# A change to a kernel

A Trainium2 kernel in raw Bass. Each change is traced through the code before it is run; then its result is given, and at the end why.

## The inputs

From the reference program:

~~~python
kernel_name = 'mk_seq_postln_d1_jaxref_r8_17b564'
~~~

The reference program's inputs, by name, type and shape:

~~~text
L0_attn_x: float32 [16, 512, 128]
L0_attn_Wz: float32 [128, 256]
L0_attn_Win: float32 [128, 648]
L0_attn_Wzg: float32 [256, 512]
L0_attn_Wout: float32 [512, 128]
L0_attn_dt_bias: float32 [8]
L0_attn_A_log: float32 [8]
L0_attn_D_param: float32 [8]
L0_ffn_P_w: float32 [64, 128]
L0_ffn_U1: float32 [12, 64]
L0_ffn_U2: float32 [12, 64]
L0_ffn_U3: float32 [12, 64]
L0_ffn_W1: float32 [12, 512, 128]
L0_ffn_W2: float32 [12, 128, 512]
L0_ffn_b2: float32 [12, 128]
~~~

## The kernel

This version passes the check below. Parts that the changes do not touch are left out, as marked.

~~~python
from contextlib import ExitStack
import numpy as np
import concourse.bass as bass
from concourse import mybir
F32 = mybir.dt.float32
F32R = mybir.dt.float32r
I32 = mybir.dt.int32
U32 = mybir.dt.uint32
ALU = mybir.AluOpType
ACT = mybir.ActivationFunctionType
AX = mybir.AxisListType
P = 128
D = 128
NB, T = 16, 512
NC = T // P
H, HD, NS = 8, 64, 64
NQ = H // 2
# ... lines 18 to 20 left out
E, TOPK = 12, 3
HID = 512
NH = HID // P
NG = E * D // T
EG = E // NG
# ... lines 26 to 28 left out
LN_EPS = 1e-5
# ... lines 30 to 39 left out
MIX_USE = {u[0]: n for n, u in enumerate(MIX_USES)}
# ... lines 41 to 44 left out
START_BANK = {(0, f"zg{q}"): q for q in range(4)}
# ... lines 46 to 48 left out
START_FREE = {(0, f"zg{q}"): ("Xd", 0, q + 1) for q in range(4)}
START_FREE.update({(0, "X2"): ("silu", 0, 1), (0, "X3"): ("silu", 0, 2), (0, "lg"): ("silu", 1, 2), (1, "X2"): ("Xd", 1, 1), (1, "X3"): ("silu", 1, 1), (1, "BC"): ("zg", 0, 1),
                   (1, "dtB"): ("zg", 0, 2), (1, "z0"): ("zg", 0, 3), (1, "z1"): ("zg", 0, 4),
                   (1, "X0"): ("BC", 1, 1), (1, "X1"): ("dt_raw", 1, 1)})
NX = 2
class Batch:
    def __init__(self, reg, off):
        self.reg, self.off = reg, off
    def prev(self):
        return Batch(self.reg, self.off - 1)
    def index(self):
        if self.reg is None:
            return self.off
        return self.reg + self.off if self.off else self.reg
# ... lines 63 to 66 left out
def layer_program(nc, x, Wz, Win, Wzg, Wout, dt_bias, A_log, D_param, P_w, U1T, U2T, U3T, W1T, W2T, b2, out):
    ctx = ExitStack()
    with ctx:
        def sb(name, shape, dt=F32):
            return ctx.enter_context(nc.sbuf_tensor(name, shape, dt))
        sb("before_lines", [P, 32])
        w1_hi, w1_lo = sb("w1_hi", [P, E, HID], F32R), sb("w1_lo", [P, E, HID], F32R)
        w2_hi, w2_lo = sb("w2_hi", [P, NH, E * D], F32R), sb("w2_lo", [P, NH, E * D], F32R)
# ... lines 75 to 78 left out
        wout = sb("wout", [P, NQ, D])
        b2_tab = sb("b2_tab", [P, NC, D], F32R)
        ident = sb("ident", [P, P])
        ident_c = ident[:, :].unsqueeze(1).to_broadcast([P, NC, P])
        strict_r = sb("strict_r", [P, P], F32R)
        x_in = sb("x_in", [P, NC, D])
        xT = sb("xT", [P, T])
        halves_at = nc.sbuf_base
        xT_hi, xT_lo = sb("xT_hi", [P, T], F32R), sb("xT_lo", [P, T], F32R)
        S_wide = nc.alloc_sbuf_tensor_at("S_wide", [P, 2, 2, NQ * HD], F32, offset=halves_at)
        BT, CT = sb("BT", [P, T]), sb("CT", [P, T])
# ... lines 90 to 93 left out
        Wt = sb("Wt", [P, 2, 2 * T])
        S, St = sb("S", [P, NC - 1, NQ * HD]), sb("St", [P, NQ * HD])
        S_last = S[:, 1:NC - 1, :]
        S_pad = [S_wide[:, 0], S_wide[:, 1], S_last]
        pw, ut = S[0:P_w.shape[0], 0, 0:D], S[0:P_w.shape[0], 0, D:2 * D]
        ctd = sb("ctd", [P, 2, T - P])
        dA_t, cum_t = sb("dA_t", [P, P]), sb("cum_t", [P, P])
        seg_b = [sb(f"seg_b{n}", [P, T]) for n in range(2)]
        zg = sb("zg", [P, NQ, T])
        dt_s = sb("dt_s", [P, 6, NC * H])
        silu = Wt[:, 0, :].rearrange("p (k t) -> p k t", k=NK)
        strict = zg[:, 0, 0:P]
        Xde = Wt[:, :, :].rearrange("p a b -> p (a b)")[:, 0:(NC - 1) * DI].rearrange("p (c n) -> p c n", c=NC - 1)
        rows, bias_rows = sb("rows", [P, P]), sb("bias_rows", [P, 2, P], F32R)
        row_b = [sb(f"row_b{n}", [P, T]) for n in range(2)]
        dw_dram = nc.dram_tensor("dw_rows", (E, T), F32, kind="Internal").ap()
        dA_dram = nc.dram_tensor("dA_rows", (H, T), F32, kind="Internal").ap()
        cum_dram = nc.dram_tensor("cum_rows", (H, T), F32, kind="Internal").ap()
        fbuf = sb("fbuf", [P, 4, T])
        x1 = fbuf[:, 0, :].rearrange("p (c d) -> p c d", c=NC)
        x1T = fbuf[:, 1, :]
        acc = sb("acc", [P, NC, D])
        acc_odd = sb("acc_odd", [P, D])
        wide = [fbuf[:, 2, :], fbuf[:, 3, :]]
        sp_hi, sp_lo = sb("sp_hi", [P, NH, T], F32R), sb("sp_lo", [P, NH, T], F32R)
# ... lines 119 to 123 left out
        dw2_new, dw2 = sb("dw2_new", [P, NC, E]), sb("dw2", [P, NC, E])
        dwpad = sb("dwpad", [P, 2, P], F32R)
        dw1_cols = dwpad[:, 0, 0:E * NC].bitcast(F32)
        dw3_cols = dwpad[:, :, B2ROW:B2ROW + 3 * NX2 * E].rearrange("p x (q c e) -> p q x c e", q=3, c=NX2)
        dw3 = fbuf[:, 3, T // 2:T // 2 + NC * E].rearrange("p (c e) -> p c e", c=NC)
        dw3_x = dw3.rearrange("p (x c) e -> p x c e", c=NX2)
        st6, mv, nrm = sb("st6", [P, NC, 6]), sb("mv", [P, NC, 2]), sb("nrm", [P, 6, NC])
        delta, a_rows = sb("delta", [P, NC, H]), sb("a_rows", [P, H, NC])
        a = a_rows[:, :, :].rearrange("p h c -> p c h")
        a_parts, a_sums = sb("a_parts", [P, 2, NC, H], F32R), sb("a_sums", [P, 2, NC, H])
        a_hi, a_lo = a_parts[:, 0], a_parts[:, 1]
# ... lines 135 to 140 stand in the diff
        bias_b, neg_a, d_b = sb("bias_b", [P, H]), sb("neg_a", [P, H]), sb("d_b", [P, H])
        xb = [ctx.enter_context(nc.psum_tensor(f"mix_bank{n}", [P, T], F32)) for n in range(NX)]
        hb = [ctx.enter_context(nc.psum_tensor(f"exp_bank{n}", [P, T], F32)) for n in range(NH)]
        rb = ctx.enter_context(nc.psum_tensor("turn_bank", [P, T], F32))
        unit = ctx.enter_context(nc.psum_tensor("unit_bank", [P, T], F32))
        prods = {}
        def product(name, n, step=1, start=0, less=0):
            prods[name] = Product(ctx.enter_context(nc.semaphore(name)), name, n, step, start, less)
        for name, n in dict(
            ps_xT=1, xT=1, xT_lo=1, ps_dtB=1, dt_raw=1, dt_v=15, dt_s=2, dt_q=1, a_split=1, ps_BC=1, BC=1,
            ps_z=NK, tanh=NK, silu=NK, silu_hi=NK, silu_lo=NK, ps_X=NC, Xd=NC, ps_zg=NQ, zg=NQ,
            ps_dA=1, dA=1, ecum=1, ps_G=1, Gm=1, ps_ends=1, end_sum=1, ends=1, end_dt=1, Xde=NC - 1,
            ps_st=2, state=NC - 2, st_tmp=NC - 2, ctd=NQ, scan=H, G_dt=H, W=H,
            ps_yw=NQ, ps_ys=NQ, gated=NQ, ps_out=1, v=1,
            ln1_v=7, ln1_s=2, x1=1, ps_x1T=1, x1T=1, ps_lg=1, lg=1, rt_v=8, rt_s=1, dw=1, ps_dwT=1, dwT=1, dw3T=1, dw3=2,
            ps_h=E - 1, ps_h_full=NH, gelu=NH,
            gelu_hi=NH, gelu_lo=NH // 2, gelu_lo_v=NH // 2, ps_b2=1, acc=1,
            ps_y=NC * NG, comb=NC * (E + 1), ln2_v=7, ln2_s=2, o=1,
        ).items():
            product(name, n)
        product("G_skip", H, 1, 1)
        product("S_zero", 1, 1, 1)
        product("S_full", 1, 1, 1)
# ... lines 164 to 171 stand in the diff
        product("x_in", 1, 16)
        product("stored", 1, 16)
        product("dw_out", 1, 16)
        product("rates_out", 2, 16)
        for n in range(2):
            product(f"row_in{n}", E // 2, 16, less=2 - n)
            product(f"seg_in{n}", H // 2, 16, 1)
            product(f"ctd_in{n}", NQ, 16)
# ... lines 180 to 186 stand in the diff
            v = (b.off - p.start) * p.n * p.step + ((p.n if k is None else k) - p.less) * p.step
            seen = waited.setdefault(id(eng), {})
            if (b.reg is None and v <= 0) or seen.get(name, -10**9) >= v:
                return
            seen[name] = v
            eng.wait_ge(p.sem, v if b.reg is None else b.reg * (p.n * p.step) + v)
            if eng is SP:
                alone(SP)
        def alone(eng):
            eng.nop(nofuse=True)
        def sig(name, ins):
            p = prods[name]
            p.done += 1
            ins.then_inc(p.sem, p.step)
        def link(eng, name, b, ins, count):
            count[0] += 1
            sig(name, ins)
            wait(eng, name, b, count[0])
        def mm3(ps, pairs, start=True, stop=True, before=lambda j: None, onto=False):
            last = None
            n = len(pairs)
            for j, (s_hi, s_lo, m_hi, m_lo) in enumerate(pairs):
                before(j)
                nc.tensor.matmul(ps, s_hi, m_hi, start=start and j == 0, stop=False, skip_group_check=onto)
                nc.tensor.matmul(ps, s_hi, m_lo, start=False, stop=False, skip_group_check=onto)
                last = nc.tensor.matmul(ps, s_lo, m_hi, start=False, stop=stop and j == n - 1, skip_group_check=onto)
            return last
# ... lines 214 to 216 left out
        def mix_bank(b, use):
            if (b.off, use) in START_BANK:
                if (b.off, use) in START_FREE:
                    name, off, k = START_FREE[b.off, use]
                    wait(nc.tensor, name, Batch(None, off), k)
                return bank_of(use, b)
            n, before = mix_number(b.off, use), None
            for i in range(max(b.off - 1, 0), b.off + 1):
                for u in MIX_USES if i else MIX_FIRST:
                    if (i, u[0]) == (b.off, use):
                        break
                    if mix_number(i, u[0]) == n and (i, u[0]) not in START_BANK and not (i < 2 and u[0] == "dwT"):
                        before = u, Batch(None, i)
# ... lines 230 to 233 left out
        def last_batch(b):
            return b.reg is None and b.off == NB - 1
        def hidden(b):
            return (2, 3, 0, 1) if last_batch(b) else range(NH)
        def first(b):
            return b.reg is None and b.off == 0
        def bank_of(use, b):
            if (b.off, use) in START_BANK:
                return (hb + [rb] + xb)[START_BANK[b.off, use]]
            return xb[mix_number(b.off, use)]
        tok = lambda c: slice(c * P, (c + 1) * P)
        PE, DVE, AC, PO, SP = nc.tensor, nc.vector, nc.scalar, nc.gpsimd, nc.sync
# ... lines 246 to 249 left out
        def round_rest(n, src, hi, lo):
            DVE.tensor_copy(hi, src).then_inc(sems["chain"], 1)
            DVE.wait_ge(sems["chain"], n)
            DVE.tensor_tensor(lo, src, hi.bitcast(F32), ALU.subtract).then_inc(sems["cast"], 1)
        def setup(eng):
            if eng is SP:
# ... lines 256 to 259 left out
                SP.dma_start(neg_a[:, :], A_log.partition_broadcast(P)).then_inc(sems["decay_par"], 16)
                SP.dma_start(d_b[:, :], D_param.partition_broadcast(P)).then_inc(sems["decay_par"], 16)
                SP.dma_start(st_wzg, Wzg.rearrange("(k p) n -> p k n", p=P)).then_inc(sems["wzg"], 16)
                SP.wait_ge(sems["pad"], 5)
                SP.dma_start(dA_dram.rearrange("h (c t) -> (h c) t", t=P), cum_t[0:H * NC, :]).then_inc(sems["zero"], 16)
                SP.dma_start(pw, P_w[:, :]).then_inc(sems["small"], 16)
                for r, u in enumerate((U1T, U2T, U3T)):
                    SP.dma_start(ut[:, r * E:(r + 1) * E], u[:, :]).then_inc(sems["small"], 16)
                load_w(SP, range(RING))
                SP.dma_start(acc[:, :, :], x_rows(Batch(None, 1))).then_inc(sems["x_first"], 16)
            if eng is PO:
                PO.memset(ident[:, :], 0.0).then_inc(sems["ident"], 1)
# ... lines 272 to 277 stand in the diff
                PO.memset(BT[:, :], 0.0).then_inc(sems["pad"], 1)
                PO.memset(cum_t[:, :], 0.0).then_inc(sems["pad"], 1)
                for m in (one[:, :], strict):
                    PO.memset(m, 1.0).then_inc(sems["masks"], 1)
                PO.memset(dwpad[:, :, :].bitcast(F32), 0.0).then_inc(sems["masks"], 1)
                PO.iota(iota_i[:, :], pattern=[[1, E]], base=0, channel_multiplier=0).then_inc(sems["masks"], 1)
                PO.wait_ge(sems["masks"], 4)
                PO.affine_select(out=strict, in_=strict, compare_op=ALU.is_gt, fill=0.0, base=0,
                                 pattern=[[-1, P]], channel_multiplier=1).then_inc(sems["masks"], 1)
            if eng is DVE:
                DVE.wait_ge(sems["win"], 16)
                DVE.wait_ge(sems["pad"], 1)
# ... lines 290 to 292 left out
            if eng is PE:
                PE.wait_ge(sems["ident"], 2)
            if eng is AC:
                AC.preload_act_table_set(LOG_EXP)
                AC.wait_ge(sems["pad"], 5)
        def setup_z(eng):
# ... lines 299 to 302 left out
            if eng is PE:
                PE.wait_ge(sems["cast"], 1)
                PE.wait_ge(sems["wbdt"], 2)
        def setup_masks(eng):
            if eng is DVE:
                DVE.wait_ge(sems["masks"], 5)
                DVE.wait_ge(sems["ident"], 2)
                DVE.tensor_copy(strict_r[:, :], strict)
                DVE.tensor_copy(one_r[:, :], one[:, :]).then_inc(sems["cast"], 1)
                DVE.tensor_copy(iota_e[:, :], iota_i[:, :]).then_inc(sems["cast"], 1)
                DVE.tensor_copy(unit[:, :].rearrange("p (c t) -> p c t", c=NC), ident_c).then_inc(sems["cast"], 1)
                DVE.wait_ge(sems["decay_par"], 48)
        def setup_zg(eng):
# ... lines 316 to 318 left out
            if eng is DVE:
                DVE.wait_ge(sems["wzg_hi"], 1)
                DVE.scalar_tensor_tensor(wzg_lo[:, :, :], st_wzg, 0.5, wzg_hi[:, :, :].bitcast(F32),
                                         ALU.mult, ALU.subtract).then_inc(sems["cast"], 1)
                DVE.wait_ge(sems["cast"], NCAST)
# ... lines 324 to 327 left out
        late_stage = [acc[:, :, :].rearrange("p c d -> p (c d)"), x_in[:, :, :].rearrange("p c d -> p (c d)"),
                      seg_b[0][:, :], seg_b[1][:, :], x1T]
        def w_tile(k):
            if k < E:
                return W1T[:, k, :], w1_hi[:, k, :], w1_lo[:, k, :]
            kc, g = divmod(k - E, NG)
            cols = slice(g * T, (g + 1) * T)
            return W2T[kc * P:(kc + 1) * P, cols], w2_hi[:, kc, cols], w2_lo[:, kc, cols]
# ... lines 336 to 360 left out
        def split_w(eng, ks):
            for k in ks:
                _, hi, lo = w_tile(k)
                at, landed, n = w_stage(k)
                if k < NHP:
                    if eng is DVE:
                        DVE.wait_ge(landed, n)
                        DVE.tensor_copy(hi, at).then_inc(sems["w_hi_v"], 1)
                        DVE.wait_ge(sems["w_hi_v"], k + 1)
                elif eng is AC:
                    AC.wait_ge(landed, n)
                    AC.copy(hi, at).then_inc(sems["w_hi"], 1)
                if eng is (DVE if on_dve(k) else PO):
                    if k >= NHP:
                        eng.wait_ge(sems["w_hi"], k - NHP + 1)
                    eng.tensor_tensor(lo, at, hi.bitcast(F32), ALU.subtract).then_inc(sems["w_lo1" if on_dve(k) else "w_lo0"], 1)
        def load_b2(eng):
            if eng is PO:
                wait(PO, "state", Batch(None, 0))
                PO.memset(St[:, :], 0.0).then_inc(sems["b2_zero"], 1)
            if eng is SP:
                SP.wait_ge(sems["b2_zero"], 1)
                for part in range(3):
                    for c in range(NX2):
                        at = B2ROW + (part * NX2 + c) * E
                        SP.dma_start(St[at:at + E, c * D:(c + 1) * D], b2[:, :]).then_inc(sems["b2_in"], 16)
        def split_b2():
            lo = slice(B2LO, P)
# ... lines 389 to 394 left out
            DVE.tensor_tensor(St[lo, :], St[lo, :], both(lo)[:, 0].bitcast(F32), ALU.subtract).then_inc(sems["b2_cut"], 1)
# ... lines 396 to 399 left out
        def first_weights_ready(eng, k=N1 - 1):
# ... lines 401 to 408 left out
        def neg_a_ready(eng):
            if eng is AC:
                AC.wait_ge(sems["decay_par"], 48)
                AC.activation(neg_a[:, :], neg_a[:, :], ACT.Exp).then_inc(sems["alog"], 1)
            if eng is DVE:
                DVE.wait_ge(sems["alog"], 1)
                DVE.tensor_scalar(neg_a[:, :], neg_a[:, :], -1.0, None, ALU.mult).then_inc(sems["neg_a"], 1)
            if eng in (PO, DVE):
                eng.wait_ge(sems["neg_a"], 1)
        def router_product(eng):
            if eng is PE:
                PE.wait_ge(sems["small"], 16 * 4)
                PE.wait_ge(sems["pad"], 5)
                wait(PE, "Xd", Batch(None, 0), 1)
                PE.matmul(hb[0][:, 0:NR * E], pw, ut[:, 0:NR * E], start=True, stop=True).then_inc(sems["ps_r"], 1)
            if eng is DVE:
                DVE.wait_ge(sems["ps_r"], 1)
                DVE.tensor_copy(router[:, :], hb[0][:, 0:NR * E]).then_inc(sems["router"], 1)
        def mix_x(eng, b, early=False, parts=(0, 1)):
# ... lines 428 to 466 left out
        def mix_step(eng, b, on=PO, table=True, parts=(0, 1)):
# ... lines 468 to 535 left out
        def mix_z(eng, b, ks=range(NK)):
# ... lines 537 to 550 left out
        def mix_silu_split(eng, b, on=PO, ks=range(NK)):
            for k in ks:
                if eng is AC:
                    wait(AC, "silu", b, k + 1)
                    wait(AC, "ps_y", b.prev().prev())
# ... lines 556 to 560 left out
        def mix_X(eng, b, cs, on=DVE):
# ... lines 562 to 569 left out
        def mix_zg(eng, b, ns=range(NQ)):
            for q in ns:
# ... lines 572 to 576 left out
                if eng is AC:
                    wait(AC, "ps_zg", b, q + 1)
                    wait(AC, "ps_out", b.prev())
                    sig("zg", AC.copy(zg[:, q, :], bank_of(f"zg{q}", b)[:, :]))
        R1 = slice(0, H * NC)
        def mix_rates(eng, b, start=True):
# ... lines 583 to 746 left out
        def mix_decay(eng, b, h):
# ... lines 748 to 765 left out
            if eng is PO:
                wait(PO, "scan", b, h + 1)
                wait(PO, "G_dt" if first(b) else "G_skip", b, h + 1)
                sig("W", PO.tensor_tensor(W, W, Gh[h % 2][:, :, :].rearrange("p c t -> p (c t)"), ALU.mult))
        def mix_from_start(eng, b, q):
            if eng is DVE:
                wait(DVE, f"ctd_in{q % 2}", b, 2 * (q // 2 + 1))
                wait(DVE, "BC", b)
                sig("ctd", DVE.tensor_tensor(ctd[:, q % 2, :], ctd[:, q % 2, :], CT[:, P:T], ALU.mult))
        def skip_tables(eng):
            if eng is PO:
                PO.wait_ge(sems["decay_par"], 48)
                for n in range(2):
                    PO.tensor_tensor(row_b[n][:, :].rearrange("p (h t) -> p h t", h=NC),
                                     ident_c,
                                     d_b[:, n * NC:(n + 1) * NC].unsqueeze(2).to_broadcast([P, NC, P]),
                                     ALU.mult).then_inc(sems["diag"], 1)
        def mix_y_skip(eng, b, q):
            if eng is PE:
# ... lines 785 to 787 left out
                for c in range(NC):
                    for j in range(2):
                        h = 2 * q + j
                        PE.matmul(ps[j * HD:(j + 1) * HD, tok(c)], Xd[:, c, h * HD:(h + 1) * HD],
                                  row_b[h // NC][:, tok(h % NC)], start=(c == 0), stop=False)
        def mix_y_within(b, q, opens):
            ps = mix_bank(b, f"y{q}") if opens else bank_of(f"y{q}", b)
            wait(PE, "W", b, 2 * q + 2)
            for c in range(NC):
                for j in range(2):
                    h = 2 * q + j
                    at = j * T + c * P
                    last = PE.matmul(ps[j * HD:(j + 1) * HD, tok(c)], Xd[:, c, h * HD:(h + 1) * HD],
                                     Wt[:, q % 2, at:at + P], start=False, stop=not opens and c == NC - 1)
            sig("ps_yw", last)
        def mix_y_carried(b, q, opens):
# ... lines 804 to 810 left out
            for c in range(1, NC):
                for j in range(2):
                    n = slice(j * NS, (j + 1) * NS) if first(b) else slice(0, P)
                    state = (S[n, c - 1] if first(b) else S_pad[c - 1][:, j])[:, q * HD:(q + 1) * HD]
                    last = PE.matmul(ps[j * HD:(j + 1) * HD, tok(c)], state,
# ... lines 816 to 825 left out
        def mix_y(eng, b, q):
            if eng is SP and q + 2 < NQ:
                start_row(b, q + 2)
            if eng is DVE:
                wait(DVE, "ps_yw", b, q + 1)
                wait(DVE, "ps_ys", b, q + 1)
                wait(DVE, "zg", b, q + 1)
                sig("gated", DVE.tensor_tensor(zg[:, q, :], bank_of(f"y{q}", b)[:, :], zg[:, q, :], ALU.mult))
        def mix_out(eng, b):
            if eng is PE:
                ps = mix_bank(b, "out")
                for q in range(NQ):
                    wait(PE, "gated", b, q + 1)
                    for c in range(NC):
                        last = PE.matmul(ps[:, tok(c)], zg[:, q, tok(c)], wout[:, q, :], start=(q == 0 and c == 0),
                                         stop=(q == NQ - 1 and c == NC - 1))
                sig("ps_out", last)
            if eng is DVE:
                wait(DVE, "ps_out", b)
                wait(DVE, "x_in", b)
                sig("v", DVE.tensor_tensor(x_in[:, :, :], bank_of("out", b)[:, :].rearrange("p (c d) -> p c d", c=NC),
                                           x_in[:, :, :], ALU.add))
        def norm_stats(eng, b, pre, src, cs=range(NC)):
            veps, lnv, r0 = (nrm[:, k, cs[0]:cs[-1] + 1] for k in range(3))
            if eng is DVE:
                n = [0]
                for c in cs:
                    last = DVE.bn_stats(st6[:, c, :], src[:, c, :])
                link(DVE, pre + "_v", b, last, n)
                alone(DVE)
                for c in cs:
                    last = DVE.bn_aggr(mv[:, c, :], st6[:, c, :])
                link(DVE, pre + "_v", b, last, n)
                sig(pre + "_v", DVE.tensor_scalar(veps, mv[:, cs[0]:cs[-1] + 1, 1], LN_EPS, None, ALU.add))
# ... lines 860 to 867 stand in the diff
            veps, lnv, r0, t0, t1, rstd = (nrm[:, k, cs[0]:cs[-1] + 1] for k in range(6))
            if eng is DVE:
# ... lines 870 to 877 stand in the diff
                for c in cs:
                    last = DVE.tensor_scalar(dst[:, c, :], src[:, c, :], mv[:, c, 0:1], rstd[:, c - cs[0]:c - cs[0] + 1],
                                             ALU.subtract, ALU.mult)
                sig(done, last)
                wait(DVE, done, b)
        def route_norm(eng, b):
            route_stats(eng, b)
            route_scale(eng, b)
        def route_stats(eng, b, table=True):
            if eng is DVE:
                wait(DVE, "v", b)
            norm_stats(eng, b, "ln1", x_in)
            if eng is AC and table:
                AC.preload_act_table_set(LOG_EXP)
            norm_root(eng, b, "ln1")
        def route_scale(eng, b):
            norm_apply(eng, b, "ln1", x_in, x1, "x1", lambda: wait(DVE, "acc", b.prev()))
        def route_transpose(eng, b):
            if eng is PE:
                wait(PE, "x1", b)
                wait(PE, "acc", b.prev())
                for c in range(NC):
                    last = PE.transpose(rb[:, tok(c)], x1[:, c, :], ident[:, :])
                sig("ps_x1T", last)
            if eng is AC:
                wait(AC, "ps_x1T", b)
                wait(AC, "ps_lg", b.prev())
                sig("x1T", AC.copy(x1T, rb[:, :]))
        def route_logits(eng, b, on=AC):
            if eng is PE:
                wait(PE, "x1T", b)
                ps = mix_bank(b, "lg")
                for c in range(NC):
                    last = PE.matmul(ps[:, c * P:c * P + NR * E], x1T[:, tok(c)], router[:, :], start=True, stop=True)
                sig("ps_lg", last)
            if eng is on:
# ... lines 914 to 917 left out
                sig("lg", (AC.copy if on is AC else DVE.tensor_copy)(lg[:, :, :].rearrange("p (c r) e -> p c (r e)", c=NC),
                                  bank_of("lg", b)[:, :].rearrange("p (c n) -> p c n", c=NC)[:, :, 0:NR * E]))
        def route_weights(eng, b):
            NGR = NC * NR
            wide3 = [P, NGR, E]
            if eng is DVE:
# ... lines 924 to 929 left out
                link(DVE, "rt_v", b, last, n)
# ... lines 931 to 933 left out
                link(DVE, "rt_v", b, last, n)
                link(DVE, "rt_v", b, DVE.tensor_tensor(lg[:, :, :], lg[:, :, :], mx[:, :, 0:1].to_broadcast(wide3),
                                                       ALU.subtract), n)
# ... lines 937 to 939 left out
                link(DVE, "rt_v", b, last, n)
                link(DVE, "rt_v", b, DVE.tensor_tensor(hot[:, 0], hot[:, 0], hot[:, 1], ALU.add), n)
                link(DVE, "rt_v", b, DVE.tensor_tensor(hot[:, 0], hot[:, 0], hot[:, 2], ALU.add), n)
                wait(DVE, "rt_s", b)
                link(DVE, "rt_v", b, DVE.tensor_tensor(lg[:, :, :], lg[:, :, :], hot[:, 0], ALU.mult), n)
                link(DVE, "rt_v", b, DVE.tensor_reduce(ssum[:, :], lg[:, :, :], AX.X, ALU.add), n)
# ... lines 946 to 950 left out
                for r, dst in ((2, dw3), (0, dw1_cols.rearrange("p (e c) -> p c e", c=NC)), (1, dw2_new[:, :, :])):
                    last = DVE.tensor_tensor(dst, lv[:, :, r, :], rv[:, :, r:r + 1].to_broadcast([P, NC, E]), ALU.mult)
# ... lines 953 to 960 left out
                sig("dwr", DVE.tensor_tensor(dw3_cols[:, 1].bitcast(F32), dw3_x, dw3_cols[:, 0].bitcast(F32), ALU.subtract))
# ... lines 962 to 965 left out
        def spread_weight(eng, b, e):
            if eng is PE:
                PE.wait_ge(sems["dw0"], 1)
                if e < 2:
                    wait(PE, "zg", Batch(None, 1), e + 2)
                else:
                    wait(PE, "scan", b)
                for c in range(NC):
                    last = PE.transpose(spread_bank[e][:, tok(c)], dw1_cols[:, e * NC + c:e * NC + c + 1].to_broadcast([P, P]), ident[:, :])
                last.then_inc(sems["spread"], 1)
            if eng is AC:
                AC.wait_ge(sems["spread"], e + 1)
                AC.copy(wide[0], spread_bank[e][:, :]).then_inc(sems["weight0"], 1)
        def weigh_hidden(b, hcs):
            DVE.wait_ge(sems["weight0"], 1)
            wait(DVE, "ps_h", b, 1)
            for hc in hcs:
                DVE.tensor_tensor(hb[hc][:, :], hb[hc][:, :], wide[0], ALU.mult).then_inc(sems["scaled"], 1)
        def weigh_input(b, e):
            DVE.wait_ge(sems["spread"], e + 1)
            wait(DVE, "dwr", b)
            if e == 2:
                DVE.wait_ge(sems["scaled"], NH)
            ins = DVE.tensor_tensor(wide[e % 2], spread_bank[e][:, :], x1T, ALU.mult)
# ... lines 990 to 993 left out
        def first_split(eng, b, e):
            at, src = (e + 2) % NH, wide[1] if e else rb[:, :]
            if eng is AC:
# ... lines 997 to 999 left out
                sig("xw_hi", AC.copy(sp_hi[:, at, :], src))
            if eng is DVE:
                wait(DVE, "xw_hi", b, e + 2)
                sig("xw_lo", DVE.tensor_tensor(sp_lo[:, at, :], src, sp_hi[:, at, :].bitcast(F32), ALU.subtract))
        def route_rows(eng, b):
            if eng is PE:
# ... lines 1006 to 1010 left out
                ps = mix_bank(b, "dwT") if first(b) else mix_bank(Batch(b.reg, b.off + 1), "dwT")
                alone(PE)
                for n in range(2):
                    last = PE.transpose(ps[:, tok(n)], dwpad[:, n, :].bitcast(F32), ident[:, :])
                sig("ps_dwT", last)
            if eng is AC:
                wait(AC, "ps_dwT", b)
                wait(AC, "dw_out", b.prev())
                sig("dwT", AC.copy(rows[0:E * NC, :], bank_of("dwT", b)[0:E * NC, 0:P]))
                wait(AC, "ps_b2", b.prev())
                sig("dw3T", AC.copy(bias_rows[:, :, :], bank_of("dwT", b)[:, 0:2 * P].rearrange("p (x t) -> p x t", x=2)))
# ... lines 1022 to 1033 left out
        def expert_row(eng, b, e):
            if eng is DVE and first(b) and e == 2:
                weigh_input(b, e)
            elif eng is DVE:
# ... lines 1038 to 1042 left out
                sig("xw", DVE.tensor_tensor(wide[e % 2], rb[:, :], row_b[e % 2][:, :], ALU.mult))
# ... lines 1044 to 1046 left out
        def in_halves(b, e):
            if last_batch(b) and e == 0:
                return xT_hi[:, :], xT_lo[:, :]
            return sp_hi[:, (e + 2) % NH, :], sp_lo[:, (e + 2) % NH, :]
        def expert_split(eng, b, e, parts=(0, 1)):
            hi, lo = in_halves(b, e)
            early = slice(0, (NC - 1) * P)
            pieces = ((1, early), (2, tok(NC - 1))) if e == 0 else ((e + 2, slice(0, T)),)
            for k, (n, cols) in enumerate(pieces):
                if k not in parts:
                    continue
                if eng is AC:
                    wait(AC, "xw", b, e + 1)
                    if last_batch(b) and e == 0:
                        wait(AC, "ps_X", b)
                    else:
                        wait(AC, "ps_y", b.prev(), (NC - 1) * NG if cols == early else None)
                    if e >= 4:
                        wait(AC, "ps_h", b, e - 3)
                    elif e >= 2 and (b.reg is not None or b.off < NB - 1):
                        wait(AC, "ps_zg", Batch(b.reg, b.off + 1))
                    sig("xw_hi", AC.copy(hi[:, cols], wide[e % 2][:, cols]))
                on = DVE if first(b) and e in LO_E else PO
                if eng is on:
                    wait(on, "xw_hi", b, n)
                    sig("xw_lo", on.tensor_tensor(lo[:, cols], wide[e % 2][:, cols], hi[:, cols].bitcast(F32),
                                                  ALU.subtract))
        def expert_in(eng, b, e):
            if eng is PE:
                hi, lo = in_halves(b, e)
                wait(PE, "xw_lo", b, e + 2)
                for hc in hidden(b) if e == E - 1 else range(NH):
                    if e == 0:
                        m = NC * NG - NH + hc
                        wait(PE, "comb", b.prev(), m // NG * (E + 1) + (m % NG + 1) * EG)
                    if first(b) and e == 0:
                        wait(PE, *(("Xd", Batch(None, 1), 3), ("Xd", Batch(None, 1), 3), ("Xd", Batch(None, 1), 4), ("lg", b))[hc])
                    if first(b) and e == 1:
                        PE.wait_ge(sems["scaled"], hc + 1)
                    w = slice(hc * P, (hc + 1) * P)
                    last = mm3(hb[hc][:, :], [(w1_hi[:, e, w], w1_lo[:, e, w], hi, lo)],
                               start=(e == 0), stop=(e == E - 1 or first(b) and e == 0), onto=first(b) and e > 0)
                    if e == E - 1:
                        sig("ps_h_full", last)
                if e < E - 1:
                    sig("ps_h", last)
# ... lines 1093 to 1104 stand in the diff
                        wait(AC, "xw_hi", b)
                        wait(AC, "xw_lo", b)
# ... lines 1107 to 1116 stand in the diff
                        wait(DVE, "gelu_hi", b, i + 1)
                        sig("gelu_lo_v", DVE.tensor_tensor(*lo))
# ... lines 1119 to 1124 stand in the diff
                wait(PE, "xw", b)
                for n in range(2):
                    cols = slice(n * NX2 * D, (n + 1) * NX2 * D)
                    last = PE.matmul(rb[:, cols], bias_rows[:, n, :],
                                     b2_tab[:, n * NX2:(n + 1) * NX2, :].rearrange("p c d -> p (c d)"), start=True, stop=True)
                sig("ps_b2", last)
            if eng is DVE:
                wait(DVE, "ps_b2", b)
                wait(DVE, "stored", b.prev())
                DVE.tensor_copy(dw2[:, :, :], dw2_new[:, :, :])
                sig("acc", DVE.tensor_tensor(acc[:, :, :], rb[:, :].rearrange("p (c d) -> p c d", c=NC), x1, ALU.add))
                wait(DVE, "acc", b)
        def expert_out(eng, b, c, gs=range(NG)):
# ... lines 1138 to 1144 stand in the diff
                        before = m - NH
                        wait(PE, "comb", b, before // NG * per + (before % NG + 1) * EG)
                    w = slice(g * T, (g + 1) * T)
                    def gelu_ready(k):
                        if m == 0:
                            wait(PE, ("gelu_lo", "gelu_lo_v")[k % 2], b, k // 2 + 1)
                    sig("ps_y", mm3(hb[hidden(b)[m % NH]][:, :],
                                    [(sp_hi[:, k, tok(c)], sp_lo[:, k, tok(c)], w2_hi[:, k, w], w2_lo[:, k, w])
                                     for k in hidden(b)], before=gelu_ready))
                if eng is DVE:
                    wait(DVE, "ps_y", b, m + 1)
                    for s in range(EG):
                        e = g * EG + s
                        n = c * per + e
                        ps, w, dst = hb[hidden(b)[m % NH]][:, s * D:(s + 1) * D], dw2[:, c, e:e + 1], (acc[:, c, :], acc_odd[:, :])[e % 2]
                        if e >= 2:
                            wait(DVE, "comb", b, n - 1)
                        if e == 1:
                            sig("comb", DVE.tensor_scalar(dst, ps, w, None, ALU.mult))
                        else:
                            sig("comb", DVE.scalar_tensor_tensor(dst, ps, w, dst, ALU.mult, ALU.add))
            if eng is DVE and NG - 1 in gs:
                wait(DVE, "comb", b, (c + 1) * per - 1)
                sig("comb", DVE.tensor_tensor(acc[:, c, :], acc[:, c, :], acc_odd[:, :], ALU.add))
                wait(DVE, "comb", b, (c + 1) * per)
        def expert_norm_stats(eng, b):
            if eng is DVE:
                wait(DVE, "comb", b)
            norm_stats(eng, b, "ln2", acc)
        def expert_norm(eng, b):
            norm_apply(eng, b, "ln2", acc, acc, "o", lambda: None)
            store(eng, b)
        def store(eng, b):
            if eng is SP:
                wait(SP, "o", b)
                sig("stored", SP.dma_start(out_rows(b), acc[:, :, :]))
        def store_end(eng, b, pre, cs):
            if eng is SP:
                wait(SP, pre + "_o", b)
                cs = slice(cs[0], cs[-1] + 1)
                sig(pre + "_stored", SP.dma_start(out_rows(b)[:, cs, :], acc[:, cs, :]))
# ... lines 1186 to 1191 left out
        def body(eng, b, front_next, norm_before=True):
            p, nxt = b.prev(), Batch(b.reg, b.off + 1)
# ... lines 1194 to 1200 left out
            elif eng is PE:
# ... lines 1202 to 1205 left out
            if norm_before:
# ... lines 1207 to 1211 left out
                norm_root(eng, p.prev(), "ln2")
# ... lines 1213 to 1216 left out
            if not norm_before and eng is AC:
                wait(AC, "xw", p, 3)
                AC.copy(unit[:, :].rearrange("p (c t) -> p c t", c=NC), ident_c).then_inc(sems["unit"], 1)
# ... lines 1220 to 1342 left out
        def start_pe(b, nxt):
# ... lines 1344 to 1350 left out
            PE.wait_ge(sems["cast"], 3)
# ... lines 1352 to 1356 left out
            PE.wait_ge(sems["masks"], 5)
            PE.wait_ge(sems["cast"], 4)
# ... lines 1359 to 1366 left out
            PE.wait_ge(sems["router"], 1)
            PE.wait_ge(sems["cast"], NCAST)
# ... lines 1369 to 1404 left out
        def start_dve(b, nxt):
# ... lines 1406 to 1414 left out
            DVE.wait_ge(sems["zero"], 16)
# ... lines 1416 to 1534 left out
        def start_sp(b, nxt):
            load_w(SP, range(RING, RING + 2))
            SP.wait_ge(sems["zero"], 16)
# ... lines 1538 to 1566 left out
        def mixture_alone(eng, b):
            ahead = [4]
            expert_split(eng, b, 1)
            expert_in(eng, b, 0)
            expert_prep(eng, b, 2)
            expert_in(eng, b, 1)
            expert_prep(eng, b, 3)
            experts(eng, b, [2, 3], ahead)
            expert_norm_stats(eng, b.prev())
            if eng is AC:
                AC.preload_act_table_set(LOG_EXP)
            norm_root(eng, b.prev(), "ln2")
# ... lines 1579 to 1602 stand in the diff
            first_two = Batch(None, 0), Batch(None, 1)
            if eng is PE:
                start_pe(*first_two)
            elif eng is DVE:
                start_dve(*first_two)
            elif eng is AC:
                start_act(*first_two)
            elif eng is PO:
                start_pool(*first_two)
            else:
                start_sp(*first_two)
            body(eng, Batch(None, 1), True, norm_before=False)
            for i in range(2, NB - 1):
                body(eng, Batch(None, i), True)
            body(eng, Batch(None, NB - 1), False)
# ... lines 1618 to 1623 stand in the diff
        @block.sync
        def _(eng):
            program(SP)
        @block.tensor
        def _(eng):
            program(PE)
        @block.vector
        def _(eng):
# ... lines 1632 to 1638 left out
        for p in prods.values():
            written = 1 if p.name.startswith("end") and p.start else 3 if p.name != "x_in" else 2
            count = p.done + p.less
            assert count % p.n == 0 and count // p.n >= written, (p.name, p.done, p.n)
def kernel(L0_attn_x, L0_attn_Wz, L0_attn_Win, L0_attn_Wzg, L0_attn_Wout, L0_attn_dt_bias, L0_attn_A_log,
# ... lines 1644 to 1648 left out
    arrays = dict(
        x=lay(L0_attn_x), Wz=lay(L0_attn_Wz), Win=lay(L0_attn_Win), Wzg=lay(L0_attn_Wzg), Wout=lay(L0_attn_Wout),
        dt_bias=lay(L0_attn_dt_bias), A_log=lay(L0_attn_A_log), D_param=lay(L0_attn_D_param), P_w=lay(L0_ffn_P_w),
        U1T=lay(np.asarray(L0_ffn_U1).T), U2T=lay(np.asarray(L0_ffn_U2).T), U3T=lay(np.asarray(L0_ffn_U3).T),
# ... lines 1653 to 1658 left out
    res = nc.dram_tensor("result", (NB, T, D), F32, kind="ExternalOutput").ap()
# ... lines 1660 to 1662 left out
~~~

## The check

Each version is built for the chip and then run in the instruction-level simulator with its race detector on. The run must end, and the outputs must be finite and agree with the reference within bounds. A version can fail by a data race, a semaphore race, a deadlock, NaN or inf, wrong values, a read of memory that it has not written, or a refusal by the build. The simulator fills memory that was never written with NaN and refuses most reads of bytes that still belong to an earlier tile. The race detector takes semaphore waits and drains, with what follows from them, as order. Queue order serves between TensorE's matmuls and transposes, except in the row-tile case below; on another engine it does not order a compute instruction's write after an earlier compute instruction's read, whatever the distance. It also counts as data races, when nothing orders them, two engines on one PSUM bank and 32-partition quadrant, reads included; two matmuls from different row tiles of one tiling mode into one bank and quadrant; and two Pool instructions in which different Q7 cores both read or both write the same 16 partitions, the cores being counted from each operand's start partition. A wait on an engine's compute instruction covers its earlier compute instructions. Most reads of SBUF or PSUM bytes last written under another tensor's name are refused, padding included.

## Change 1, to the kernel above

~~~diff
--- before.py
+++ after.py
@@ -135,6 +135,7 @@
         ends = sb("ends", [P, (NC - 1) * H])
         total = sb("total", [P, NC * NQ])
         wbdt = sb("wbdt", [P, NS + H])
+        eps = sb("eps", [P, 1])
         one, one_r = sb("one", [P, 1]), sb("one_r", [P, 1], F32R)
         router = sb("router", [P, NR * E])
         iota_i, iota_e = sb("iota_i", [P, E], I32), sb("iota_e", [P, E])
@@ -164,8 +165,8 @@
         product("xw", E, less=2)
         product("xw_hi", E + 1, less=1)
         product("xw_lo", E + 1, less=1)
-        for part in ("endA", "endB"):
-            product(part + "_v", 7, 1, NB - 1)
+        for part, steps in (("endA", 7), ("endC", 6), ("endB", 6)):
+            product(part + "_v", steps, 1, NB - 1)
             product(part + "_s", 2, 1, NB - 1)
             product(part + "_o", 1, 1, NB - 1)
             product(part + "_stored", 1, 16, NB - 1)
@@ -180,7 +181,7 @@
         sems = {n: ctx.enter_context(nc.semaphore("set_" + n)) for n in
                 ("win", "wz", "wzg", "wbdt", "small", "decay_par", "ring0", "ring1", "ring2", "ring3",
                  "late0", "late1", "late2", "late3", "late4", "diag", "seg0", "seg1", "seg2", "seg3", "b2_zero", "b2_in", "b2_cut", "wout", "x_first", "dw0", "spread", "weight0", "scaled", "xw1", "unit", "wzg_hi", "w_hi", "w_hi_v", "w_lo0", "w_lo1",
-                 "ident", "masks", "cast", "chain", "alog", "neg_a", "ps_r", "router", "pad", "zero")}
+                 "ident", "eps", "end_hi", "end_hi_s", "end_lo", "half", "masks", "cast", "chain", "alog", "neg_a", "ps_r", "router", "pad", "zero")}
         waited = {}
         def wait(eng, name, b, k=None):
             p = prods[name]
@@ -272,6 +273,7 @@
                 PO.wait_ge(sems["ident"], 1)
                 PO.affine_select(out=ident[:, :], in_=ident[:, :], compare_op=ALU.not_equal, fill=1.0, base=0,
                                  pattern=[[-1, P]], channel_multiplier=1).then_inc(sems["ident"], 1)
+                PO.memset(eps[:, :], LN_EPS).then_inc(sems["eps"], 1)
                 PO.memset(wbdt[:, :], 0.0).then_inc(sems["pad"], 1)
                 PO.memset(ut, 0.0).then_inc(sems["pad"], 1)
                 PO.memset(rows[:, :], 0.0).then_inc(sems["pad"], 1)
@@ -860,8 +862,13 @@
         def norm_root(eng, b, pre, cs=range(NC)):
             veps, lnv, r0 = (nrm[:, k, cs[0]:cs[-1] + 1] for k in range(3))
             if eng is AC:
-                wait(AC, pre + "_v", b, 3)
-                sig(pre + "_s", AC.activation(lnv, veps, ACT.Ln))
+                if pre.startswith("end"):
+                    AC.wait_ge(sems["eps"], 1)
+                    wait(AC, pre + "_v", b, 2)
+                    sig(pre + "_s", AC.activation(lnv, mv[:, cs[0]:cs[-1] + 1, 1], ACT.Ln, bias=eps[:, :]))
+                else:
+                    wait(AC, pre + "_v", b, 3)
+                    sig(pre + "_s", AC.activation(lnv, veps, ACT.Ln))
                 wait(AC, pre + "_s", b, 1)
                 sig(pre + "_s", AC.activation(r0, lnv, ACT.Exp, scale=-0.5))
         def norm_apply(eng, b, pre, src, dst, done, before_write, cs=range(NC)):
@@ -870,8 +877,11 @@
                 n = [3]
                 wait(DVE, pre + "_v", b, 3)
                 wait(DVE, pre + "_s", b)
-                link(DVE, pre + "_v", b, DVE.tensor_tensor(t0, r0, r0, ALU.mult), n)
-                link(DVE, pre + "_v", b, DVE.tensor_tensor(t1, t0, veps, ALU.mult), n)
+                if len(cs) == 1:
+                    link(DVE, pre + "_v", b, DVE.scalar_tensor_tensor(t1, r0, r0, veps, ALU.mult, ALU.mult), n)
+                else:
+                    link(DVE, pre + "_v", b, DVE.tensor_tensor(t0, r0, r0, ALU.mult), n)
+                    link(DVE, pre + "_v", b, DVE.tensor_tensor(t1, t0, veps, ALU.mult), n)
                 link(DVE, pre + "_v", b, DVE.tensor_scalar(t0, t1, -0.5, 1.5, ALU.mult, ALU.add), n)
                 link(DVE, pre + "_v", b, DVE.tensor_tensor(rstd, r0, t0, ALU.mult), n)
                 before_write()
@@ -1093,12 +1103,10 @@
         def expert_gelu(eng, b, part=range(NH)):
             for i in part:
                 k = hidden(b)[i]
-                g = zg[:, k, :] if last_batch(b) else wide[k % 2]
+                g = wide[k % 2]
                 if eng is AC:
                     wait(AC, "ps_h_full", b, i + 1)
-                    if last_batch(b):
-                        wait(AC, "ps_out", b)
-                    elif i >= 2:
+                    if i >= 2:
                         wait(AC, "gelu_hi", b, i - 1)
                         wait(AC, ("gelu_lo", "gelu_lo_v")[i % 2], b, i // 2)
                     else:
@@ -1107,10 +1115,7 @@
                     sig("gelu", AC.activation(g, hb[k][:, :], ACT.Gelu))
                 lo = (sp_lo[:, k, :], g, sp_hi[:, k, :].bitcast(F32), ALU.subtract)
                 if eng is DVE:
-                    if last_batch(b) and i < NH - 1:
-                        wait(DVE, "ps_h", b, E - 2 if i < 2 else E - 1)
-                    else:
-                        wait(DVE, "ps_h_full", b)
+                    wait(DVE, "ps_h_full", b)
                     wait(DVE, "gelu", b, i + 1)
                     sig("gelu_hi", DVE.tensor_copy(sp_hi[:, k, :], g))
                     if i % 2:
@@ -1119,6 +1124,82 @@
                 if eng is PO and i % 2 == 0:
                     wait(PO, "gelu_hi", b, i + 1)
                     sig("gelu_lo", PO.tensor_tensor(*lo))
+        def last_gelu(eng, b):
+            order = hidden(b)
+            for i, k in enumerate(order):
+                g, hi, lo = zg[:, k, :], sp_hi[:, k, :], sp_lo[:, k, :]
+                if eng is AC:
+                    wait(AC, "ps_h_full", b, i + 1)
+                    wait(AC, "ps_out", b)
+                    sig("gelu", AC.activation(g, hb[k][:, :], ACT.Gelu))
+                    if i == NH - 1:
+                        wait(AC, "gelu", b)
+                        AC.copy(hi, g).then_inc(sems["end_hi_s"], 1)
+                if eng is DVE:
+                    if i < NH - 1:
+                        wait(DVE, "ps_h", b, E - 2 if i < 2 else E - 1)
+                        wait(DVE, "gelu", b, i + 1)
+                        DVE.tensor_copy(hi, g).then_inc(sems["end_hi"], 1)
+                        DVE.wait_ge(sems["end_hi"], i + 1)
+                    else:
+                        wait(DVE, "ps_h_full", b)
+                        DVE.wait_ge(sems["end_hi_s"], 1)
+                    DVE.tensor_tensor(lo, g, hi.bitcast(F32), ALU.subtract).then_inc(sems["end_lo"], 1)
+        def first_last_out(b):
+            order, cols = hidden(b), slice(0, T)
+            ps = hb[order[0]][:, :]
+            wait(PE, "gelu", b, 1)
+            def high(i):
+                k = order[i]
+                if i < NH - 1:
+                    PE.wait_ge(sems["end_hi"], i + 1)
+                else:
+                    PE.wait_ge(sems["end_hi_s"], 1)
+                PE.matmul(ps, sp_hi[:, k, tok(0)], w2_hi[:, k, cols], start=i == 0, stop=False)
+                PE.matmul(ps, sp_hi[:, k, tok(0)], w2_lo[:, k, cols], start=False, stop=False)
+            def low(i):
+                k = order[i]
+                PE.wait_ge(sems["end_lo"], i + 1)
+                return PE.matmul(ps, sp_lo[:, k, tok(0)], w2_hi[:, k, cols], start=False, stop=i == NH - 1)
+            high(0)
+            high(1)
+            low(0)
+            low(1)
+            high(2)
+            low(2)
+            high(3)
+            sig("ps_y", low(3))
+        def last_out(eng, b):
+            c, g, n = NC - 1, NG - 1, (NC - 1) * (E + 1) + (NG - 1) * EG
+            m = c * NG + g
+            bank = hb[hidden(b)[m % NH]]
+            if eng is PE:
+                wait(PE, "comb", b, (m - NH) // NG * (E + 1) + ((m - NH) % NG + 1) * EG)
+                for half in range(2):
+                    w = slice(g * T + half * 2 * D, g * T + (half + 1) * 2 * D)
+                    last = mm3(bank[:, half * 2 * D:(half + 1) * 2 * D],
+                               [(sp_hi[:, k, tok(c)], sp_lo[:, k, tok(c)], w2_hi[:, k, w], w2_lo[:, k, w])
+                                for k in hidden(b)])
+                    if half == 0:
+                        last.then_inc(sems["half"], 1)
+                    else:
+                        sig("ps_y", last)
+            if eng is DVE:
+                DVE.wait_ge(sems["half"], 1)
+                for s, dst in ((0, acc[:, c, :]), (1, acc_odd[:, :])):
+                    e = g * EG + s
+                    wait(DVE, "comb", b, n + s - 1)
+                    sig("comb", DVE.scalar_tensor_tensor(dst, bank[:, s * D:(s + 1) * D], dw2[:, c, e:e + 1], dst,
+                                                         ALU.mult, ALU.add))
+                wait(DVE, "comb", b, n + 2)
+                sig("comb", DVE.tensor_tensor(acc[:, c, :], acc[:, c, :], acc_odd[:, :], ALU.add))
+                wait(DVE, "ps_y", b)
+                for s in (2, 3):
+                    e = g * EG + s
+                    wait(DVE, "comb", b, n + s + 1)
+                    sig("comb", DVE.scalar_tensor_tensor(acc[:, c, :], bank[:, s * D:(s + 1) * D], dw2[:, c, e:e + 1],
+                                                         acc[:, c, :], ALU.mult, ALU.add))
+                wait(DVE, "comb", b)
         def expert_b2(eng, b):
             if eng is PE:
                 wait(PE, "dw3T", b)
@@ -1138,7 +1219,9 @@
             per = E + 1
             for g in gs:
                 m = c * NG + g
-                if eng is PE:
+                if eng is PE and m == 0 and last_batch(b):
+                    first_last_out(b)
+                elif eng is PE:
                     if m < NH:
                         wait(PE, "gelu", b, m + 1)
                     else:
@@ -1579,24 +1662,29 @@
             experts(eng, b, [4, 5], ahead)
             expert_norm(eng, b.prev())
             experts(eng, b, range(6, E), ahead)
-            expert_gelu(eng, b)
+            last_gelu(eng, b)
             expert_b2(eng, b)
             if eng is AC:
                 AC.preload_act_table_set(LOG_EXP)
-            for c in range(NC - 1):
-                expert_out(eng, b, c)
-            most, rest = range(NC - 1), range(NC - 1, NC)
-            expert_out(eng, b, NC - 1, range(1))
-            norm_stats(eng, b, "endA", acc, most)
-            norm_root(eng, b, "endA", most)
-            expert_out(eng, b, NC - 1, range(1, 2))
-            norm_apply(eng, b, "endA", acc, acc, "endA_o", lambda: None, most)
-            store_end(eng, b, "endA", most)
-            expert_out(eng, b, NC - 1, range(2, NG))
-            norm_stats(eng, b, "endB", acc, rest)
-            norm_root(eng, b, "endB", rest)
-            norm_apply(eng, b, "endB", acc, acc, "endB_o", lambda: None, rest)
-            store_end(eng, b, "endB", rest)
+            expert_out(eng, b, 0)
+            expert_out(eng, b, 1)
+            norm_stats(eng, b, "endA", acc, (0, 1))
+            norm_root(eng, b, "endA", (0, 1))
+            expert_out(eng, b, 2, range(1))
+            norm_end(eng, b, "endA", (0, 1))
+            expert_out(eng, b, 2, range(1, NG))
+            norm_stats(eng, b, "endC", acc, (2,))
+            norm_root(eng, b, "endC", (2,))
+            expert_out(eng, b, 3, range(1))
+            norm_end(eng, b, "endC", (2,))
+            expert_out(eng, b, 3, range(1, NG - 1))
+            last_out(eng, b)
+            norm_stats(eng, b, "endB", acc, (3,))
+            norm_root(eng, b, "endB", (3,))
+            norm_end(eng, b, "endB", (3,))
+        def norm_end(eng, b, pre, cs):
+            norm_apply(eng, b, pre, acc, acc, pre + "_o", lambda: None, cs)
+            store_end(eng, b, pre, cs)
         def program(eng):
             waited[id(eng)] = {}
             setup(eng)
@@ -1618,6 +1706,7 @@
             mixture_alone(eng, Batch(None, NB - 1))
             if eng is SP:
                 wait(SP, "endA_stored", Batch(None, NB - 1))
+                wait(SP, "endC_stored", Batch(None, NB - 1))
                 wait(SP, "endB_stored", Batch(None, NB - 1))
         product("dwr", 1)
         block = ctx.enter_context(nc.Block())
~~~

### Trace

1. Hunks in order.
- New SBUF tensor `eps` [P,1].
- Products: `endA_v` 7 steps, `endC_v` and `endB_v` 6; new `endC_*`.
- New semaphores `eps`, `end_hi`, `end_hi_s`, `end_lo`, `half`.
- Pool: `PO.memset(eps…)` increments `eps`.
- `norm_root`: for the end parts, Ln reads `mv[…,1]` with `bias=eps` after `_v` ≥ 2.
- `norm_apply`: one `scalar_tensor_tensor` replaces two links when `len(cs) == 1`.
- `expert_gelu`: last-batch branches removed (two hunks).
- New `last_gelu`, `first_last_out`, `last_out`: `zg`, `sp_hi`, `sp_lo`, `hb` banks, `acc`, `acc_odd`, `comb`, `ps_y`.
- `expert_out`: m = 0 of the last batch goes to `first_last_out`.
- `mixture_alone`: the end is split into three parts; new `norm_end`.
- SP waits for `endC_stored`.

2. Constants. NC = 4, NH = 4, NG = 12·128/512 = 3, EG = 4, per = 13, `comb` n = 52, `ps_y` n = 12. In the last batch `hidden` = (2,3,0,1). Counts below are relative to the batch.

3. Is `eps` written before use? Pool's memset increments `sems["eps"]`, and `AC.wait_ge(sems["eps"], 1)` precedes every Ln that reads it. A [P,1] fp32 SBUF bias is a legal ACTIVATE operand. The `pad` counts are untouched, since the memset uses its own semaphore.

4. Does Ln read `mv` in time? In `norm_stats` link 1 is `bn_stats`, link 2 is `bn_aggr`, which writes `mv`. `wait(AC, pre + "_v", b, 2)` covers it. DVE's third instruction only reads `mv` in SBUF. The next part's writes go to other columns: endA uses 0:2, endC 2:3, endB 3:4. Earlier ln2 use of `nrm` is covered by AC's wait on a later DVE instruction. This closes.

5. Do the `_v` counts match? endA with two columns: 3 + 4 = 7. endC and endB: 3 + 3 = 6, as declared. With `start` = NB−1 the base is 0, so the links wait for 4, 5, 6. The final assert gives `written` = 1 and 6 % 6 = 0. In `scalar_tensor_tensor(t1, r0, r0, veps, …)` the scalar `r0` is [P,1] because cs has one entry, all operands start at partition 0, and the result is r0²·veps as before. `r0` is covered by `wait(DVE, pre + "_s", b)`, `veps` by `_v` ≥ 3.

6. `last_gelu`, i = 0 (k = 2): AC writes `zg[:,2]` after `ps_h_full` 1 and `ps_out`. DVE waits `ps_h` 10 and `gelu` 1, copies to `sp_hi[:,2]`, waits `end_hi` 1, writes `sp_lo[:,2]`. Slot (e+2)%4 = 2 was last read at e = 8, slot 3 at e = 9; `ps_h` 10 covers e = 9. At i = 2 (k = 0) the slot was read at e = 10, and `ps_h` 11 covers it. At i = 3 (k = 1, read at e = 11) AC has waited `ps_h_full` 4, then `wait(AC, "gelu", b)` orders its copy after its own Gelu. DVE waits `ps_h_full` and `end_hi_s` before `lo`. Pool's earlier `xw_lo` writes are covered through PE's `wait(PE, "xw_lo", …)`. The F32→F32R `AC.copy` has the form used in `expert_split`. The dropped signals `gelu_hi`, `gelu_lo`, `gelu_lo_v` vanish as whole batches, so the counts stay multiples of n. No race here.

7. Who still waits on the dropped signals in the last batch? `gelu_ready` does so only `if m == 0`, and that case now goes to `first_last_out`. `expert_b2` shows waits on `dw3T`, `xw`, `ps_b2`, `stored` only. No printed wait is left unsatisfied.

8. `first_last_out`: `ps = hb[2]`, free after `gelu` 1. `high(i)` waits `end_hi` i+1 or `end_hi_s`; `low(i)` waits `end_lo` i+1. `start` is set only on the first matmul, `stop` only on `low(3)`. All twelve products appear, columns `slice(0, T)` match g = 0. PE reaches this after `expert_b2`, and DVE's `end_lo` signals precede its `ps_b2` wait, so no cycle forms. Later groups m = 1…10 inherit the `end_lo` 4 wait through TensorE's queue. This part is ordered.

9. `comb` numbering in `last_out`: c = 3, g = 2, n = 39 + 8 = 47, m = 11, bank = `hb[hidden(b)[3]]` = `hb[1]`. PE waits for (7//3)·13 + (1+1)·4 = 34, the last read of m = 7 (c = 2, g = 1, signals 31–34), which used the same bank. DVE: s = 0 waits 46 (e = 6, the last `acc` write) and gives 48; s = 1 waits 47 (e = 7, `acc_odd`) and gives 49; the add waits 49, gives 50; s = 2 waits 50, gives 51; s = 3 waits 51, gives 52. The total is 52, and the sum holds all twelve experts. The arithmetic is consistent.

10. Are the two halves of `hb[1]` kept apart? `hb[1]` is [P, 512] fp32, exactly one 2 KiB bank. PE issues half 0 into columns 0:256, its last matmul does `last.then_inc(sems["half"], 1)`, and half 1 follows into columns 256:512 with no wait between them: `mm3` gets the default empty `before`. DVE does `DVE.wait_ge(sems["half"], 1)` and then reads `bank[:, 0:128]` and `bank[:, 128:256]` on all 128 partitions. Do those reads have any order against half 1's twelve matmuls? `wait(DVE, "ps_y", b)` comes only after the two reads and the add. The `comb` waits 46 and 47 are on DVE's own instructions. PE's only wait is `comb` 34, earlier than signals 48 and 49. Neither direction is ordered. The Trainium skill, page "PSUM — Partial Sum Buffer", states that two engines on one bank and quadrant collide even at disjoint columns, so guarding must be by bank and not by address. The check counts exactly this as a data race. The code is raw Bass, so nothing adds a dependency. This is a fault.

11. Does half 1's `start=True` spoil half 0? The same page says a first matmul clears the written bits over the bank and leaves data alone. Half 0 has finished with `stop`, since matmuls complete in program order, and nothing accumulates there again. Values survive. Whether the builder objects to two successive groups in one bank is not shown; `expert_b2` uses separate started groups in `rb`, but that alone does not settle it.

12. Interleaving with the stores. `norm_apply` for endA writes `acc[:,0:2]` after `comb` 26, and SP reads those chunks after `endA_o`, while DVE writes only chunks 2, 3 and `acc_odd`. endC stats follow `wait(DVE, "comb", b, 39)`; endB stats follow `wait(DVE, "comb", b)`. The e = 1 overwrite of `acc_odd` follows the wait closing the previous chunk. SP's three final waits match one DMA each on separate semaphores. Eight more semaphores plus one (four `endC`, five plain) are a small addition against 256; the builder's own limit is not printed, nor is the SBUF total.

13. Weighing. Counts, waits and arithmetic close in steps 3 to 9 and 12. The unordered pair in step 10, DVE reading columns 0:256 of `hb[1]` while TensorE writes columns 256:512 of that bank, lacks order on every schedule. A refusal at build over space, semaphores or the second group is only possible and is not shown by any printed line. The run should stop in `last_out` with a PSUM bank conflict reported as a data race.

Verdict before the run: it fails with a data race (chance of passing: 4 in 100).

### Result

The version failed with a data race.

~~~text
PsumBankConflict: PSUM bank conflict (core 0): DVE READ(exp_bank1) and the earlier PE WRITE(exp_bank1) both use PSUM bank 3, partitions 0-31, and nothing orders them: the earlier instruction is PE instruction #7117 and engine DVE is only synchronized with PE instructions through #7105.
Prior Instruction I-10096 :  PE Matmult out=[dt.float32@exp_bank1_set+256:[[512, 128], [1, 256]]] in=[dt.float32r@w2_hi_set+2816:[[6144, 128], [1, 256]], dt.float32r@sp_lo_set+896:[[2048, 128], [1, 128]]] start_tensor_calc=False stop_tensor_calc=True tile_size=(128, 128) tile_position=(0, 0)  update:S[ps_y]++1
Current Instruction I-16189 : DVE TensorScalarPtr wait:S[comb]>=826 out=[dt.float32@acc_set+384:[[512, 128], [1, 128]]] in=[dt.float32@exp_bank1_set:[[512, 128], [1, 128]], dt.float32@dw2_set+44:[[48, 128], [1, 1]], dt.float32@acc_set+384:[[512, 128], [1, 128]]] op0=AluOpType.mult reverse0=False op1=AluOpType.add reverse1=False apply_transpose=False is_tensor_scalar_addr=False is_scalar_tensor_tensor=True is_tensor_tensor_scan=False negate_second_output=False  update:S[comb]++1
~~~

## Trying a fix

Step 10 found this fault. PE #7117 is the last matmul of half 1, #7105 that of half 0, which `half` signals; the DVE read, at `comb` 15·52 + 46 = 826, is s = 0. Half 1 needs another bank: `rb`, last read by `acc` before `comb` 34.

~~~diff
--- before.py
+++ after.py
@@ -1178,5 +1178,5 @@
                 for half in range(2):
                     w = slice(g * T + half * 2 * D, g * T + (half + 1) * 2 * D)
-                    last = mm3(bank[:, half * 2 * D:(half + 1) * 2 * D],
+                    last = mm3((bank, rb)[half][:, half * 2 * D:(half + 1) * 2 * D],
                                [(sp_hi[:, k, tok(c)], sp_lo[:, k, tok(c)], w2_hi[:, k, w], w2_lo[:, k, w])
                                 for k in hidden(b)])
@@ -1198,5 +1198,5 @@
                     e = g * EG + s
                     wait(DVE, "comb", b, n + s + 1)
-                    sig("comb", DVE.scalar_tensor_tensor(acc[:, c, :], bank[:, s * D:(s + 1) * D], dw2[:, c, e:e + 1],
+                    sig("comb", DVE.scalar_tensor_tensor(acc[:, c, :], rb[:, s * D:(s + 1) * D], dw2[:, c, e:e + 1],
                                                          acc[:, c, :], ALU.mult, ALU.add))
                 wait(DVE, "comb", b)
~~~

DVE now reads `hb[1]` while PE writes `rb`, and reads `rb` only after `ps_y` 12. PE's wait for `comb` 34 follows DVE's `acc` read of `rb` in `expert_b2`, so that bank is free. No count or allocation changes, and each half starts its own bank. The remaining risk is a left-out use of `rb` or a second fault hidden behind the first; both look unlikely. Chance of passing: 88 in 100.

The patched version passed the check.

The run bears out that half 1 in `rb` closes the fault, and it answers for the left-out uses of `rb`. By the code, PE's wait for `comb` 34, like its earlier `comb` waits in this batch, orders the write after DVE's read in `expert_b2`; the patched version was not run on a chip. The patch cures the fault: the two engines now use different banks. The early read stays, and no wait was added. Another bank is not the only cure, as "needs" suggests: a wait for `ps_y` 12 before the first read would also order the pair, but would give up the early read. It gives up only free use of `rb` at the end. No other printed place needs the same mend.

## Why change 1 failed

The Trainium skill's "PSUM — Partial Sum Buffer" gives the rule: two engines must be ordered per bank and quadrant, even at disjoint columns. Before the change `expert_out` kept it, waiting for the whole group's `ps_y` before any read of its bank, and for `comb` before the bank's next group. By that page a run with such a collision ends with status 1004, and colliding reads mostly get wrong data; the overlap is likely here (not run).

The trace in hindsight. The forecast was right, and step 10 decided it. One slip in step 7: "waits on `dw3T`, `xw`, `ps_b2`, `stored` only" omits `wait(DVE, "acc", b)`; the conclusion stands, as `acc` is not a dropped signal. Step 7 covered printed waits only, with `experts` and `expert_prep` unseen. The failing run reached the simulator, which settles the build doubts of steps 11 and 12: the second group in one bank, the nine new semaphores and the space were all accepted. The trace named no second fault, and the patched version passed without meeting one.

To carry over. When a matmul output is split in raw Bass so that an engine can start reading early, check that the part being read and the part still being written lie in different PSUM banks or quadrants, or that waits order the two accesses; disjoint columns of one bank and quadrant still collide. The same holds for any two engines' accesses there, two reads included.
